# Base increments for the fallback path's semaphores, and first-use handling of the output buffers in the node update

A Trainium2 kernel in raw Bass, reviewed for correctness before it was run.

## The reference

~~~python
import numpy as np
import jax
import jax.numpy as jnp
def _softmax(x, axis=-1):
    return jax.nn.softmax(x, axis=axis)
def _gelu(x):
    return jax.nn.gelu(x, approximate=True)
def _silu(x):
    return jax.nn.silu(x)
def _sigmoid(x):
    return jax.nn.sigmoid(x)
def _layernorm(x, axis=-1, eps=1e-05):
    m = jnp.mean(x, axis=axis, keepdims=True)
    v = jnp.var(x, axis=axis, keepdims=True)
    return (x - m) / jnp.sqrt(v + eps)
def _scatter_add(tgt, idx, src, axis=0):
    return tgt.at[idx].add(src)
def _segment_sum(src, seg, n):
    return jax.ops.segment_sum(src, seg, n)
kernel_name = 'mk_gnn_resnorm_d1_gnn_r8_0dd9b1'
def setup_inputs(seed: int=0):
    np.random.seed(seed)
    _w = jnp.asarray
    def _rec_inputs():
        import jax
        import jax.numpy as jnp
        _gk = jax.random.key(seed)
        x = -0.000202 + 1 * jax.random.normal(jax.random.fold_in(_gk, 1), (12500, 128), jnp.float32)
        _s = jax.random.randint(jax.random.fold_in(_gk, 2), (100000,), 0, 12500, jnp.int32)
        _d = jax.random.randint(jax.random.fold_in(_gk, 3), (100000,), 0, 12500, jnp.int32)
        _loop = jnp.arange(12500, dtype=jnp.int32)
        src = jnp.concatenate([_s, _d, _loop])
        dst = jnp.concatenate([_d, _s, _loop])
        _o = jnp.argsort(dst, stable=True)
        src = src[_o]
        dst = dst[_o]
        edge_attr_128 = -5.16925e-05 + 1.00005 * jax.random.normal(jax.random.fold_in(_gk, 11), (212500, 128), jnp.float32)
        return (x, src, dst, edge_attr_128)
    x, src, dst, edge_attr_128 = _rec_inputs()
    def _L0_gnn_setup():
        import jax, jax.numpy as jnp
        import numpy as np
        N, E, D = (6250, 100000, 128)
        LN_EPS = 1e-05
        key = jax.random.key(seed)
        ks = jax.random.split(key, 8)
        x = jax.random.normal(ks[0], (N, D), dtype=jnp.float32)
        edge_index = jax.random.randint(ks[1], (2, E), 0, N, dtype=jnp.int64)
        edge_attr = jax.random.normal(ks[2], (E, D), dtype=jnp.float32)
        s_msg = 1.0 / np.sqrt(2 * D)
        s_upd = 1.0 / np.sqrt(2 * D)
        W_msg = jax.random.uniform(ks[3], (2 * D, D), jnp.float32, -s_msg, s_msg)
        b_msg = jax.random.uniform(ks[4], (D,), jnp.float32, -s_msg, s_msg)
        W_upd = jax.random.uniform(ks[5], (2 * D, D), jnp.float32, -s_upd, s_upd)
        b_upd = jax.random.uniform(ks[6], (D,), jnp.float32, -s_upd, s_upd)
        gamma = jnp.ones((D,), jnp.float32)
        beta = jnp.zeros((D,), jnp.float32)
        return {'x': x, 'edge_index': edge_index, 'edge_attr': edge_attr, 'W_msg': W_msg, 'b_msg': b_msg, 'W_upd': W_upd, 'b_upd': b_upd, 'gamma': gamma, 'beta': beta}
    _L0_gnn_all = _L0_gnn_setup()
    _L0_gnn_in = {k: v for k, v in _L0_gnn_all.items() if k in ('W_msg', 'b_msg', 'W_upd', 'b_upd', 'gamma', 'beta')}
    del _L0_gnn_all
    return {'x': x, 'src': src, 'dst': dst, 'edge_attr_128': edge_attr_128, 'L0_gnn_W_msg': _L0_gnn_in['W_msg'], 'L0_gnn_b_msg': _L0_gnn_in['b_msg'], 'L0_gnn_W_upd': _L0_gnn_in['W_upd'], 'L0_gnn_b_upd': _L0_gnn_in['b_upd'], 'L0_gnn_gamma': _L0_gnn_in['gamma'], 'L0_gnn_beta': _L0_gnn_in['beta']}
def reference(x, src, dst, edge_attr_128, L0_gnn_W_msg, L0_gnn_b_msg, L0_gnn_W_upd, L0_gnn_b_upd, L0_gnn_gamma, L0_gnn_beta):
    import jax
    import jax.numpy as jnp
    def _L0_gnn_ref(x, edge_index, edge_attr, W_msg, b_msg, W_upd, b_upd, gamma, beta):
        import jax, jax.numpy as jnp
        import numpy as np
        N, E, D = (6250, 100000, 128)
        LN_EPS = 1e-05
        src, dst = (edge_index[0], edge_index[1])
        n = x.shape[0]
        msg_in = jnp.concatenate([x[src], edge_attr], axis=-1)
        msg = jax.nn.relu(msg_in @ W_msg + b_msg)
        summed = jax.ops.segment_sum(msg, dst, num_segments=n)
        counts = jax.ops.segment_sum(jnp.ones((msg.shape[0],), x.dtype), dst, num_segments=n)
        mean_msg = summed / jnp.maximum(counts, 1.0)[:, None]
        h = jnp.concatenate([x, mean_msg], axis=-1) @ W_upd + b_upd
        mu = jnp.mean(h, axis=-1, keepdims=True)
        var = jnp.mean(jnp.square(h - mu), axis=-1, keepdims=True)
        h = (h - mu) * jax.lax.rsqrt(var + LN_EPS) * gamma + beta
        return jax.nn.relu(h + x)
    edge_index = jnp.stack([src, dst])
    x = _layernorm(x + _L0_gnn_ref(x, edge_index, edge_attr_128, L0_gnn_W_msg, L0_gnn_b_msg, L0_gnn_W_upd, L0_gnn_b_upd, L0_gnn_gamma, L0_gnn_beta), axis=-1)
    return x
_drawn_inputs = setup_inputs
def setup_inputs(seed=0):
    import zlib
    import numpy as np
    out = dict(_drawn_inputs(seed))
    spreads = {'L0_gnn_gamma': (1.0, 0.2), 'L0_gnn_beta': (0.0, 0.1)}
    factors = {'L0_gnn_b_msg': 6.934}
    for name, (base, spread) in spreads.items():
        noise = np.random.default_rng([zlib.crc32(name.encode()), seed]).standard_normal(out[name].shape)
        drawn = base * np.exp(spread * noise) if base else spread * noise
        out[name] = jnp.asarray(drawn.astype(out[name].dtype))
    for name, factor in factors.items():
        out[name] = (out[name] * factor).astype(out[name].dtype)
    return out
~~~

## The kernel before

This version passed the check below.

Parts that the change does not touch are left out, as marked.

~~~python
from contextlib import ExitStack
import concourse.bass as bass
from concourse import mybir
P = 128
TILES = 16
GROUP = 4
GROUPS = TILES // GROUP
BLOCK = TILES * P
RING = 2 * GROUPS
LAG = 2
WIDE = 512
YRING = 5
EARLY_BLOCKS = 3
EARLY = EARLY_BLOCKS * GROUPS
YBANKS = (4, 5, 6, 4, 5)
FIRST = 4
LISTED = 6
EPS = 1e-5
ALU = mybir.AluOpType
ACT = mybir.ActivationFunctionType
F32 = mybir.dt.float32
I32 = mybir.dt.int32
U32 = mybir.dt.uint32
BF16 = mybir.dt.bfloat16
AX = mybir.AxisListType
# ... lines 26 to 33 left out
def graph_layer(nc, xT, x_rows, edgesT, src_tiles, dst_tiles, dst_rows, w_msg, b_msg, w_upd, b_upd, gamma, beta,
                out, n_nodes, n_edges):
    NB, NT, NTILES, COLS, WINDOW = sizes(n_nodes, n_edges)
    F = w_msg.shape[1]
    REST = NTILES - (NB - LAG)
    STAGED = YRING * WIDE
    assert F == P and 0 < REST and REST * F <= 512 and COLS >= 4 * STAGED
    assert NB >= LISTED + 4 and (NB - FIRST) * TILES >= (GROUPS - 1) * GROUP * F
    NS = NB * GROUPS
    NWIDE = COLS // WIDE
    YGROUPS = COLS // WIDE
    y_dram = nc.dram_tensor("y_rows", [COLS, F], F32).ap()
    spans_dram = nc.dram_tensor("spans_of_blocks", [NB, 2 * GROUPS], I32).ap()
    with ExitStack() as ctx:
        def sb(name, shape, dt=F32):
            return ctx.enter_context(nc.sbuf_tensor(name, shape, dt))
        def sem(name):
            return ctx.enter_context(nc.semaphore(name))
# ... lines 52 to 100 left out
        RF, RN = REST * F, REST * NT
# ... lines 102 to 112 left out
        banks = ctx.enter_context(nc.psum_tensor("banks", [P, 8, 512], F32))
# ... lines 114 to 156 left out
        sqrt_done = sem("sqrt_done")
        out_stored = [sem(f"out_stored{k}") for k in range(2)]
        g_start = sem("g_start")
        g_edges_in = sem("g_edges_in")
        g_idx = sem("g_idx")
        g_gathered = sem("g_gathered")
        g_z = sem("g_z")
        g_added = sem("g_added")
        g_relu = sem("g_relu")
        g_dst = sem("g_dst")
        g_onehot = sem("g_onehot")
        g_used = sem("g_used")
        g_stats = [sem(f"g_stats{k}") for k in range(2)]
        g_acc = sem("g_acc")
        g_node_in = sem("g_node_in")
        g_stored = sem("g_stored")
        block = ctx.enter_context(nc.Block())
        CONSTS = 6
        PREP = 13
        STEPS = 11
        UPDATES = NB - LAG + 1
        def turn_bank(group):
            return 7 if group < GROUPS else 6 + group % 2
        def early_after(i, k):
            return {1: 0, 3: 1}[k] + 2 * (i - (YGROUPS // YRING - 2)) if k in (1, 3) else None
        def tiles_with_edges(group):
            return max(0, min(GROUP, -(-n_edges // P) - GROUP * group))
# ... lines 184 to 191 left out
        def _(sp):
# ... lines 193 to 203 left out
                    sp.dma_start(xT_in[:, k, :], xT[:, bass.ds((YRING * i + k) * WIDE, WIDE)]).then_inc(xt_in[k], 16)
                    store_y(i - 1, k)
            with sp.Fori(1, YGROUPS // YRING - 2) as i:
                y_round(i)
            sp.dma_start(edge_buf[:, 0, :], edgesT[0, :, :]).then_inc(edges_in[0], 16)
            for i in range(YGROUPS // YRING - 2, YGROUPS // YRING):
                y_round(i)
            for k in range(YRING):
                store_y(YGROUPS // YRING - 1, k)
            sp.dma_start(edge_buf[:, 1, :], edgesT[1, :, :]).then_inc(edges_in[1], 16)
            def fetch(i, half, least):
                b = block_of(i, half)
                sp.wait_ge(z_ready, GROUPS * (b - 2) + GROUPS)
                sp.dma_start(edge_buf[:, half, :], edgesT[b, :, :]).then_inc(edges_in[half], 16)
                if least > 1:
                    sp.wait_ge(upd_step, STEPS * (b - 3))
                    node_store(sp, b - 4, half, out_stored[half])
                node_load(sp, b - 2, half, node_in[half])
            fetch(1, 0, 1)
            fetch(1, 1, 1)
            with sp.Fori(2, NB // 2) as i:
                fetch(i, 0, 2)
                fetch(i, 1, 2)
            t0 = NB - LAG
            sp.dma_start(xT_last, xT[:, t0 * NT:NTILES * NT]).then_inc(last_in, 16)
            sp.dma_start(x_last[0:NT, :, :], x_rows[t0 * NT:NTILES * NT, :].rearrange("(t p) f -> p t f", p=NT))\
              .then_inc(last_in, 16)
            for t in (t0 - 2, t0 - 1):
                sp.wait_ge(upd_step, STEPS * (t + 1))
                node_store(sp, t, t % 2, out_stored[t % 2])
            sp.wait_ge(upd_step, STEPS * UPDATES)
            sp.dma_start(out[t0 * NT:NTILES * NT, :].rearrange("(t p) f -> p t f", p=NT), hid_last[0:NT, :, :])\
              .then_inc(last_stored, 16)
            for slot in range(2):
                sp.wait_ge(out_stored[slot], 16 * (t0 // 2))
            sp.wait_ge(last_stored, 16)
            broken = sp.value_load(violation[0:1, 0:1], min_val=0, max_val=1)
            with sp.If(broken != 0):
                with sp.Fori(0, NB) as b:
                    sp.wait_ge(g_start, 1)
                    sp.wait_ge(g_z, GROUPS * b)
                    sp.dma_start(edge_buf[:, 0, :], edgesT[b, :, :]).then_inc(g_edges_in, 16)
                with sp.Fori(0, NTILES) as t:
                    node_load(sp, t, 0, g_node_in)
                    sp.wait_ge(upd_step, STEPS * (t + UPDATES + 1))
                    node_store(sp, t, 0, g_stored)
                sp.wait_ge(g_stored, 16 * NTILES)
            with sp.Else():
                sp.nop()
        @block.scalar
        def _(act):
            act.dma_start(first_idx[:, :, :], src_tiles[:, 0:LISTED, :]).then_inc(first_in, 16)
            act.dma_start(dst_row[0:NB, :], dst_rows).then_inc(dstrow_in, 16)
            act.dma_start(bias_msg[:, :], b_msg.partition_broadcast(P)).then_inc(bias_in, 16)
            act.dma_start(dst_idx[:, 0:FIRST, :], dst_tiles[:, 0:FIRST, :]).then_inc(first_dst_in, 16)
            def zero(columns):
                act.activation(columns, zeros[:, :].to_broadcast([P, columns.shape[1]]), ACT.Copy).then_inc(acc_zeroed, 1)
            def turn_back(group):
                act.wait_ge(turned, group + 1)
                act.activation(early_turned[group], banks[:, turn_bank(group), :], ACT.Copy).then_inc(turned_back, 1)
            def square_root(n, which, tiles=1):
                act.wait_ge(moments_ready, 2 * n + which + 1)
                act.activation(stdev[0:NT, which, 0:tiles], moments[0:NT, which, 0:tiles, 1], ACT.Sqrt, bias=eps[0:NT, :])\
                   .then_inc(sqrt_done, 1)
            def relu(i, half, updates=True):
                b = block_of(i, half)
                for s in range(GROUPS):
                    act.wait_ge(added[GROUPS * half + s], i + 1)
                    act.activation(msg[:, s, :], msg[:, s, :], ACT.Relu).then_inc(relu_done, 1)
                    if s >= 2 and updates:
                        square_root(b - LAG, s - 2)
            act.wait_ge(const_made, CONSTS)
            zero(acc[:, 0, :])
            act.wait_ge(prep, PREP - 3)
            act.dma_start(spans_dram, found[0:NB, :]).then_inc(spans_out, 16)
            act.wait_ge(spans_out, 16)
            act.dma_start(spans[:, :, :].rearrange("p b g -> p (b g)"),
                          spans_dram.rearrange("(a b) g -> a (b g)", a=1).to_broadcast([P, NB * 2 * GROUPS]))\
               .then_inc(spans_in, 16)
            for group in range(GROUPS):
                turn_back(group)
            zero(acc[:, 1, 0:COLS - 2 * STAGED])
            relu(0, 0, updates=False)
            act.wait_ge(y_product, YGROUPS)
            zero(acc[:, 1, COLS - 2 * STAGED:COLS - STAGED])
            for group in range(GROUPS, EARLY):
                turn_back(group)
            for k in range(YRING):
                act.wait_ge(y_stored[k], 16 * (YGROUPS // YRING))
            act.dma_start(dst_idx[:, FIRST:NB, :], dst_tiles[:, FIRST:NB, :]).then_inc(dst_in, 16)
            act.dma_start(src_idx[:, :, :], src_tiles).then_inc(src_in, 16)
            act.dma_start(wu[:, :, :], w_upd.rearrange("(a p) n -> p a n", p=P)).then_inc(consts_in, 16)
            act.dma_start(bias_upd[:, :], b_upd.partition_broadcast(P)).then_inc(consts_in, 16)
            act.dma_start(gamma_b[:, :], gamma.partition_broadcast(P)).then_inc(consts_in, 16)
            act.dma_start(beta_b[:, :], beta.partition_broadcast(P)).then_inc(consts_in, 16)
            relu(0, 1, updates=False)
            relu(1, 0)
            relu(1, 1)
            with act.Fori(2, NB // 2) as i:
                relu(i, 0)
                relu(i, 1)
            square_root(UPDATES - 1, 0, REST)
            square_root(UPDATES - 1, 1, REST)
            act.wait_ge(prep, PREP)
            broken = act.value_load(violation[0:1, 0:1], min_val=0, max_val=1)
            with act.If(broken != 0):
                with act.Fori(0, NB) as b:
                    for s in range(GROUPS):
                        act.wait_ge(g_added, GROUPS * b + s + 1)
                        act.activation(msg[:, s, :], msg[:, s, :], ACT.Relu).then_inc(g_relu, 1)
                with act.Fori(0, NTILES) as t:
                    square_root(t + UPDATES, 0)
                    square_root(t + UPDATES, 1)
            with act.Else():
                act.nop()
        @block.gpsimd
        def _(pool):
            pool.iota(iota_i[:, :], [[1, WIDE]], base=0, channel_multiplier=0).then_inc(const_made, 1)
            pool.iota(done_nodes[:, :], [[0, 1]], base=NT * (1 - LAG), channel_multiplier=NT).then_inc(const_made, 1)
            pool.memset(ones[:, :], 1.0).then_inc(const_made, 1)
            pool.memset(eps[:, :], EPS).then_inc(const_made, 1)
            pool.memset(zeros[:, :], 0.0).then_inc(const_made, 1)
            pool.iota(ident_i, [[1, P]], base=0, channel_multiplier=-1).then_inc(const_made, 1)
            def gather(table, into, j, indices, tile, done):
                pool.indirect_dma_start(
                    into[:, j * F:(j + 1) * F], None, table,
                    bass.IndirectOffsetOnAxis(ap=indices[:, tile:tile + 1].bitcast(U32), axis=0)).then_inc(done, 16)
            def gather_block(n, half, group=None):
                for s in range(GROUPS):
                    slot = GROUPS * half + s
                    pool.wait_ge(y_stored[0], 16 * (YGROUPS // YRING))
                    pool.wait_ge(idx_ready[slot], n)
                    for j in range(GROUP if group is None else tiles_with_edges(group + s)):
                        gather(y_dram, rows[:, slot, :], j, gather_idx[:, half, :], GROUP * s + j, gathered[slot])
            def gather_listed(b, s):
                slot = GROUPS * (b % 2) + s
                for j in range(GROUP):
                    gather(y_dram, rows[:, slot, :], j, first_idx[:, b, :], GROUP * s + j, gathered[slot])
            pool.wait_ge(first_in, 16)
            for group in range(EARLY):
                if group == GROUPS:
                    pool.wait_ge(prep, 3)
                for j in range(GROUP):
                    gather(x_rows, early_rows[group], j, first_idx[:, group // GROUPS, :],
                           GROUP * (group % GROUPS) + j, early_in[group])
            for k in range(YRING):
                pool.wait_ge(y_stored[k], 16 * (YGROUPS // YRING))
# ... lines 351 to 353 left out
            for s in range(GROUPS):
                if s < GROUPS - 1:
                    pool.wait_ge(turned, 2 * GROUPS + s + 1)
                else:
                    pool.wait_ge(z_ready, EARLY)
                gather_listed(4, s)
# ... lines 360 to 377 left out
            with pool.Else():
                pool.nop()
        @block.tensor
        def _(pe):
            pe.wait_ge(wm_in, 16)
            def y_products(i, k, fresh=False):
                pe.wait_ge(xt_in[k], 16 * (i + 1))
                if not fresh:
                    pe.wait_ge(y_ready, YRING * i + k - 1)
                for j in range(GROUP):
                    product = pe.matmul(banks[:, YBANKS[k], j * F:(j + 1) * F], xT_in[:, k, j * P:(j + 1) * P],
                                        wm[:, 0, :], start=True, stop=True)
                product.then_inc(y_product, 1)
            def turn(group):
                pe.wait_ge(early_in[group], 16 * GROUP)
                if group > 0:
                    pe.wait_ge(turned_back, group if group < GROUPS else group - 1)
                for j in range(GROUP):
                    product = pe.transpose(banks[:, turn_bank(group), j * P:(j + 1) * P],
                                           early_rows[group][:, j * F:(j + 1) * F], ident[:, :])
                product.then_inc(turned, 1)
            def edge_products(s, edges, early=None):
                for j in range(GROUP):
                    tile = GROUP * s + j
                    z = zp[:, s, j * F:(j + 1) * F]
                    last = pe.matmul(z, edges[:, tile * P:(tile + 1) * P], wm[:, 1, :], start=True, stop=early is None)
                    if early is not None:
                        last = pe.matmul(z, early_turned[early][:, j * P:(j + 1) * P], wm[:, 0, :], start=False, stop=True)
                return last
            def window_sums(bank_sum, bank_count, s, hot, first=True, final=True):
                for j in range(GROUP):
                    pe.matmul(bank_sum, msg[:, s, j * F:(j + 1) * F], hot[:, j, :],
                              start=(first and j == 0), stop=(final and j == GROUP - 1), skip_group_check=True)
                for j in range(GROUP):
                    last = pe.matmul(bank_count, ones[:, :], hot[:, j, :].bitcast(BF16)[:, 1::2],
                                     start=(first and j == 0), stop=(final and j == GROUP - 1), skip_group_check=True)
                return last
            def sum_group(group, s, first=False):
                bank = s % 2
                pe.wait_ge(relu_done, group + 1)
                pe.wait_ge(onehot_ready, group + 1)
                if not first:
                    pe.wait_ge(acc_done, group - 1)
                window_sums(sums[:, bank, 0:WINDOW], sums[:, bank, WINDOW:2 * WINDOW], s, onehot[:, s, :, :])\
                    .then_inc(sums_ready, 1)
            def update(n, h_bank, x_t, mean_t, tiles, landed, landed_at):
                pe.wait_ge(landed, landed_at)
                for t in range(tiles):
                    nodes = slice(t * NT, (t + 1) * NT)
                    h = hp[0:NT, h_bank, t * F:(t + 1) * F]
                    pe.matmul(h, x_t[:, nodes], wu[:, 0, :], start=True, stop=False, skip_group_check=True)
                    if t == 0:
                        pe.wait_ge(upd_step, STEPS * n + 3)
                    last = pe.matmul(h, mean_t[:, nodes], wu[:, 1, :], start=False, stop=True, skip_group_check=True)
                last.then_inc(h_ready, 1)
            for k in range(YRING):
# ... lines 434 to 441 left out
            for i in range(YGROUPS // YRING - 2, YGROUPS // YRING):
                for k in range(YRING):
                    y_products(i, k)
                    group = early_after(i, k)
                    if group is not None:
                        pe.wait_ge(edges_in[0], 16)
                        pe.wait_ge(turned_back, group + 1)
                        edge_products(group, edge_buf[:, 0, :], early=group).then_inc(z_ready, 1)
            pe.wait_ge(y_ready, YGROUPS)
            for group in range(GROUPS, EARLY):
                turn(group)
                if group in (5, 7):
                    sum_group((group - 5) // 2, (group - 5) // 2, first=True)
            sum_group(2, 2)
            def run_block(i, half, early=False, updates=True):
                b = block_of(i, half)
                for s in range(GROUPS):
                    group = GROUPS * b + s
                    if s == 0:
                        pe.wait_ge(edges_in[half], 16 * (i + 1))
                    pe.wait_ge(added[GROUPS * (1 - half) + s], i + half)
                    if early:
                        pe.wait_ge(turned_back, group + 1)
                    edge_products(s, edge_buf[:, half, :], early=group if early else None).then_inc(z_ready, 1)
                    sum_group(group - 1, (s - 1) % GROUPS)
                    if s == 2 and updates:
                        if early:
                            pe.wait_ge(consts_in, 16 * 4)
                        update(b - LAG, half, xT_buf[:, half, :], meanT, 1, node_in[half], 32 * i)
            run_block(0, 1, early=True, updates=False)
            run_block(1, 0, early=True)
            run_block(1, 1)
            with pe.Fori(2, NB // 2) as i:
                run_block(i, 0)
                run_block(i, 1)
            sum_group(NS - 1, GROUPS - 1)
            update(UPDATES - 1, 0, xT_last, mean_last, REST, last_in, 32)
            broken = pe.value_load(violation[0:1, 0:1], min_val=0, max_val=1)
            with pe.If(broken != 0):
                with pe.Fori(0, NB) as b:
                    pe.wait_ge(g_edges_in, 16 * (b + 1))
                    for s in range(GROUPS):
                        pe.wait_ge(g_added, GROUPS * b)
                        edge_products(s, edge_buf[:, 0, :]).then_inc(g_z, 1)
                    with pe.Fori(0, NWIDE) as w:
                        pe.wait_ge(g_relu, GROUPS * (b + 1))
                        pe.wait_ge(g_acc, b * NWIDE + w)
                        for s in range(GROUPS):
                            pe.wait_ge(g_onehot, (b * NWIDE + w) * GROUPS + s + 1)
                            window_sums(sums[:, 0, :], sums[:, 1, :], s, wide_onehot, first=(s == 0),
                                        final=(s == GROUPS - 1)).then_inc(g_used, 1)
                with pe.Fori(0, NTILES) as t:
                    update(t + UPDATES, 0, xT_buf[:, 0, :], meanT, 1, g_node_in, 32 * (t + 1))
            with pe.Else():
                pe.nop()
        @block.vector
        def _(dve):
            step = [0]
            def prepared(ins):
                step[0] += 1
                ins.then_inc(prep, 1)
                dve.wait_ge(prep, step[0])
            def bias_y(i, k, peeled):
                dve.wait_ge(y_product, YRING * i + k + 1)
                if not peeled:
                    dve.wait_ge(y_stored[k], 16 * i)
                dve.tensor_tensor(y_out[:, k, :].rearrange("p (j f) -> p j f", f=F),
                                  banks[:, YBANKS[k], :].rearrange("p (j f) -> p j f", f=F),
                                  bias_msg[:, :].unsqueeze(1).to_broadcast([P, GROUP, F]), ALU.add).then_inc(y_ready, 1)
            dve.wait_ge(const_made, CONSTS)
            prepared(dve.tensor_copy(iota_f[:, :], iota_i[:, :]))
            prepared(dve.tensor_copy(done_f[:, :], done_nodes[:, :]))
            dve.tensor_scalar(ident[:, :], ident_i, 0.0, None, ALU.is_equal).then_inc(ident_made, 1)
            dve.wait_ge(bias_in, 16)
            bias_y(0, 0, True)
            dve.wait_ge(dstrow_in, 16)
            prepared(dve.tensor_copy(dst_f, dst_row[0:NB, :].rearrange("p (g e) -> p g e", g=GROUPS)))
            bias_y(0, 1, True)
            prepared(dve.tensor_reduce(least[0:NB, :], dst_f, AX.X, ALU.min))
            bias_y(0, 2, True)
            prepared(dve.tensor_reduce(most[0:NB, :], dst_f, AX.X, ALU.max))
            bias_y(0, 3, True)
            prepared(dve.tensor_scalar(late[0:NB, :], least[0:NB, :], -1.0, done_f[0:NB, 0:1], ALU.mult, ALU.add))
            prepared(dve.tensor_tensor(wide[0:NB, :], most[0:NB, :], least[0:NB, :], ALU.subtract))
            prepared(dve.scalar_tensor_tensor(wide[0:NB, :], wide[0:NB, :], float(1 - WINDOW), late[0:NB, :],
# ... lines 527 to 529 left out
            assert step[0] == PREP - 3
            bias_y(0, 4, True)
            with dve.Fori(1, YGROUPS // YRING - 2) as i:
                for k in range(YRING):
                    bias_y(i, k, False)
            def early_messages(slot, s):
                dve.tensor_tensor(msg[:, s, :].rearrange("p (j f) -> p j f", f=F),
# ... lines 537 to 539 left out
            for i in range(YGROUPS // YRING - 2, YGROUPS // YRING):
                for k in range(YRING):
                    bias_y(i, k, False)
                    group = early_after(i, k)
                    if group is not None:
                        dve.wait_ge(z_ready, group + 1)
                        early_messages(group, group)
# ... lines 547 to 556 left out
            assert step[0] == PREP
            def make_onehot(i, half, s, first=False):
                b = block_of(i, half)
                if not first:
                    dve.wait_ge(sums_ready, GROUPS * (b - 1) + s + 1)
                dve.tensor_tensor(onehot[:, s, :, :],
                                  iota_f[:, 0:WINDOW].unsqueeze(1).to_broadcast([P, GROUP, WINDOW]),
                                  dst_rel[:, b, s, :].unsqueeze(2).to_broadcast([P, GROUP, WINDOW]),
                                  ALU.is_equal).then_inc(onehot_ready, 1)
            def accumulate(group, s, base, first=False):
                dve.wait_ge(sums_ready, group + 1)
                if first:
                    dve.wait_ge(acc_zeroed, 3)
                    dve.wait_ge(y_out_zeroed, YRING)
                else:
                    dve.wait_ge(acc_done, group)
                dve.tensor_tensor(acc[:, :, bass.ds(base, WINDOW)], acc[:, :, bass.ds(base, WINDOW)],
# ... lines 574 to 577 left out
            def update_steps(n, t0, tiles, h_bank, x_t, xb, r, done, mean, inverse, stats_sems, stats_at):
# ... lines 579 to 604 left out
                    wait()
                    did(dve.reciprocal(inverse, inverse))
                    wait()
                    did(dve.tensor_tensor(mean, total, inverse, ALU.mult))
                def second(landed, landed_at):
                    dve.wait_ge(landed, landed_at)
                    did(dve.tensor_tensor(xb, x_t, each_row(beta_b), ALU.add))
                    dve.wait_ge(h_ready, n + 1)
                    did(dve.tensor_tensor(r, h, each_row(bias_upd), ALU.add))
                    moments_of(0)
                def third():
                    invert(0)
                    for t in range(tiles):
                        ins = dve.scalar_tensor_tensor(r[:, t, :], r[:, t, :], moments[0:NT, 0, t, 0:1], gamma_b[0:NT, :],
                                                       ALU.subtract, ALU.mult)
                    did(ins)
                    wait()
                    for t in range(tiles):
                        ins = dve.scalar_tensor_tensor(r[:, t, :], r[:, t, :], rstd[0:NT, 0, t:t + 1], xb[:, t, :],
                                                       ALU.mult, ALU.add)
                    did(ins)
                    wait()
                    did(dve.scalar_tensor_tensor(r, r, 0.0, x_t, ALU.max, ALU.add))
                    moments_of(1)
                def fourth(stored=None, stored_at=0):
                    invert(1)
                    wait()
                    if stored is not None:
                        dve.wait_ge(stored, stored_at)
                    for t in range(tiles):
                        ins = dve.tensor_scalar(done[:, t, :], r[:, t, :], moments[0:NT, 1, t, 0:1],
                                                rstd[0:NT, 1, t:t + 1], ALU.subtract, ALU.mult)
                    did(ins)
                    assert at[0] == STEPS, at[0]
                return first, second, third, fourth
            def update_tile(n, t, slot, stats_sems, stats_at):
                return update_steps(n, t, 1, slot, x_buf[:, slot, :, :], xbeta, hid, out_buf[:, slot, :, :],
                                    meanT[:, :], inv[:, :], stats_sems, stats_at)
            def run_block(i, half, early=False, updates=True, copies=True, final=False):
                b = block_of(i, half)
                if updates:
                    first, second, third, fourth = update_tile(b - LAG, b - LAG, half,
                                                               stats_ready[2 * half:2 * half + 2], i)
                for s in range(GROUPS):
                    group = GROUPS * b + s
                    slot = GROUPS * half + s
                    make_onehot(i, half, s)
                    if s == 1 and updates:
                        dve.wait_ge(acc_done, GROUPS * b)
                        first()
                    dve.wait_ge(z_ready, group + 1)
                    if not early:
                        blocks_before = i - 2 + half
                        tiles = tiles_with_edges(group) if final else GROUP
                        dve.wait_ge(gathered[slot], 16 * (GROUP * blocks_before + tiles))
                    if early:
                        early_messages(slot, s)
                    else:
                        dve.tensor_tensor(msg[:, s, :], zp[:, s, :], rows[:, slot, :], ALU.add).then_inc(added[slot], 1)
                    if copies:
                        tiles = slice(GROUP * s, GROUP * (s + 1))
                        dve.tensor_copy(gather_idx[:, half, tiles], src_idx[:, b + 2, tiles]).then_inc(idx_ready[slot], 1)
                    if s == 1 and updates:
                        dve.wait_ge(upd_step, STEPS * (b - LAG) + 3)
                    accumulate(group - 1, (s - 1) % GROUPS, base_of(b, s - 1) if s else base_of(b - 1, GROUPS - 1))
                    if s == 2 and updates:
                        if early:
                            dve.wait_ge(consts_in, 16 * 4)
                        second(node_in[half], 32 * i)
                    if s == 3 and updates:
                        third()
                        if final and half == 1:
                            accumulate(group, s % GROUPS, base_of(b, s))
                        fourth(out_stored[half], 16 * (i - 1))
            for s in range(GROUPS):
                make_onehot(0, 0, s, first=True)
            for k in range(YRING):
                dve.wait_ge(y_stored[k], 16 * (YGROUPS // YRING))
                dve.memset(y_out[:, k, :], 0.0).then_inc(y_out_zeroed, 1)
            for s in range(GROUPS - 1):
                accumulate(s, s, base_of(0, s), first=(s == 0))
            run_block(0, 1, early=True, updates=False, copies=False)
            run_block(1, 0, early=True, copies=False)
            run_block(1, 1, copies=False)
            dve.wait_ge(src_in, 16)
            dve.wait_ge(dst_in, 16)
            relative(FIRST, NB).then_inc(dst_rel_made, 1)
            dve.wait_ge(dst_rel_made, 1)
            with dve.Fori(2, NB // 2 - 1) as i:
                run_block(i, 0)
                run_block(i, 1)
            run_block(NB // 2 - 1, 0, copies=False, final=True)
            run_block(NB // 2 - 1, 1, copies=False, final=True)
            dve.wait_ge(acc_done, NS)
            first, second, third, fourth = update_steps(
                UPDATES - 1, NB - LAG, REST, 0, x_last, xbeta_last, hid_last, hid_last, mean_last, inv_last,
                last_stats, 1)
            first()
            second(last_in, 32)
            third()
            fourth()
            broken = dve.value_load(violation[0:1, 0:1], min_val=0, max_val=1)
            with dve.If(broken != 0):
                dve.wait_ge(upd_step, STEPS * UPDATES)
                dve.wait_ge(last_stored, 16)
                dve.memset(acc[:, :, :], 0.0).then_inc(g_start, 1)
                dve.wait_ge(g_start, 1)
                with dve.Fori(0, NB) as b:
                    dve.tensor_copy(gather_idx[:, 0, :], src_idx[:, b, :]).then_inc(g_idx, 1)
                    for s in range(GROUPS):
                        dve.wait_ge(g_z, GROUPS * b + s + 1)
                        dve.wait_ge(g_gathered, 16 * TILES * (b + 1))
                        dve.wait_ge(g_used, NWIDE * GROUPS * b)
                        dve.tensor_tensor(msg[:, s, :], zp[:, s, :], rows[:, s, :], ALU.add).then_inc(g_added, 1)
                    dve.tensor_copy(wide_dst[:, :], dst_idx[:, b, :]).then_inc(g_dst, 1)
                    with dve.Fori(0, NWIDE) as w:
                        dve.wait_ge(g_dst, b * (NWIDE + 1) + w + 1)
                        for s in range(GROUPS):
                            dve.wait_ge(g_used, (b * NWIDE + w) * GROUPS + s)
                            dve.tensor_tensor(wide_onehot,
                                              iota_f[:, :].unsqueeze(1).to_broadcast([P, GROUP, WIDE]),
                                              wide_dst[:, GROUP * s:GROUP * (s + 1)].unsqueeze(2)
                                              .to_broadcast([P, GROUP, WIDE]), ALU.is_equal).then_inc(g_onehot, 1)
                        dve.wait_ge(g_onehot, (b * NWIDE + w) * GROUPS + GROUPS)
                        dve.tensor_scalar(wide_dst[:, :], wide_dst[:, :], float(WIDE), None, ALU.subtract)\
                            .then_inc(g_dst, 1)
                        dve.wait_ge(g_used, (b * NWIDE + w) * GROUPS + GROUPS)
                        dve.wait_ge(g_acc, b * NWIDE + w)
                        dve.tensor_tensor(acc[:, :, bass.ds(w * WIDE, WIDE)], acc[:, :, bass.ds(w * WIDE, WIDE)],
                                          sums[:, :, :], ALU.add).then_inc(g_acc, 1)
                dve.wait_ge(g_acc, NB * NWIDE)
                with dve.Fori(1, NTILES + 1) as m:
                    t = m - 1
                    first, second, third, fourth = update_tile(t + UPDATES, t, 0, g_stats, m)
                    first()
                    second(g_node_in, 32 * m)
                    third()
                    fourth(g_stored, 16 * t)
            with dve.Else():
                dve.nop()
def kernel(x, src, dst, edge_attr_128, L0_gnn_W_msg, L0_gnn_b_msg, L0_gnn_W_upd, L0_gnn_b_upd, L0_gnn_gamma,
           L0_gnn_beta):
    import numpy as np
    import concourse.bacc as bacc
    from concourse.bass_utils import run_bass_kernel_spmd
    x, src, dst, edges = (np.asarray(a) for a in (x, src, dst, edge_attr_128))
    n, f = x.shape
    e = src.shape[0]
    NB, NT, NTILES, COLS, _ = sizes(n, e)
    xT = np.zeros((f, COLS), x.dtype)
    xT[:, :n] = x.T
    x_rows = np.zeros((NTILES * NT, f), x.dtype)
    x_rows[:n] = x
    edges_p = np.zeros((NB * BLOCK, f), edges.dtype)
    edges_p[:e] = edges
    src_p = np.zeros((NB * BLOCK,), src.dtype)
    src_p[:e] = src
    dst_p = np.full((NB * BLOCK,), n, dst.dtype)
    dst_p[:e] = dst
    arrays = {
        "xT": xT,
        "x_rows": x_rows,
        "edgesT": np.ascontiguousarray(edges_p.reshape(NB, BLOCK, f).transpose(0, 2, 1)),
        "src_tiles": np.ascontiguousarray(src_p.reshape(NB, TILES, P).transpose(2, 0, 1)),
        "dst_tiles": np.ascontiguousarray(dst_p.reshape(NB, TILES, P).transpose(2, 0, 1)),
        "dst_rows": dst_p.reshape(NB, BLOCK),
        "w_msg": np.asarray(L0_gnn_W_msg),
        "b_msg": np.asarray(L0_gnn_b_msg),
        "w_upd": np.asarray(L0_gnn_W_upd),
        "b_upd": np.asarray(L0_gnn_b_upd),
        "gamma": np.asarray(L0_gnn_gamma),
        "beta": np.asarray(L0_gnn_beta),
    }
    nc = bacc.Bacc("TRN2", target_bir_lowering=False, num_devices=1)
    args = [nc.dram_tensor(name, a.shape, mybir.dt.from_np(a.dtype), kind="ExternalInput").ap()
            for name, a in arrays.items()]
    out = nc.dram_tensor("out", (NTILES * NT, f), mybir.dt.float32, kind="ExternalOutput").ap()
# ... lines 782 to 785 left out
~~~

## The change

The change removes every wait whose target is zero on its first trip. In the fallback branch, each of `g_stored`, `g_z`, `g_used`, `g_added` and `g_acc` gets one opening increment from a `nop` on the engine that owns it, and every wait on it rises by the same amount. In the main path, the vector engine's first two node updates have no earlier store to wait for. A `stores=False` flag therefore makes `fourth()` skip that wait.

~~~diff
--- before.py
+++ after.py
@@ -238,17 +238,18 @@
                 sp.wait_ge(out_stored[slot], 16 * (t0 // 2))
             sp.wait_ge(last_stored, 16)
             broken = sp.value_load(violation[0:1, 0:1], min_val=0, max_val=1)
             with sp.If(broken != 0):
+                sp.nop().then_inc(g_stored, 16)
                 with sp.Fori(0, NB) as b:
                     sp.wait_ge(g_start, 1)
-                    sp.wait_ge(g_z, GROUPS * b)
+                    sp.wait_ge(g_z, GROUPS * b + 1)
                     sp.dma_start(edge_buf[:, 0, :], edgesT[b, :, :]).then_inc(g_edges_in, 16)
                 with sp.Fori(0, NTILES) as t:
                     node_load(sp, t, 0, g_node_in)
                     sp.wait_ge(upd_step, STEPS * (t + UPDATES + 1))
                     node_store(sp, t, 0, g_stored)
-                sp.wait_ge(g_stored, 16 * NTILES)
+                sp.wait_ge(g_stored, 16 * NTILES + 16)
             with sp.Else():
                 sp.nop()
         @block.scalar
         def _(act):
@@ -308,9 +309,9 @@
             broken = act.value_load(violation[0:1, 0:1], min_val=0, max_val=1)
             with act.If(broken != 0):
                 with act.Fori(0, NB) as b:
                     for s in range(GROUPS):
-                        act.wait_ge(g_added, GROUPS * b + s + 1)
+                        act.wait_ge(g_added, GROUPS * b + s + 2)
                         act.activation(msg[:, s, :], msg[:, s, :], ACT.Relu).then_inc(g_relu, 1)
                 with act.Fori(0, NTILES) as t:
                     square_root(t + UPDATES, 0)
                     square_root(t + UPDATES, 1)
@@ -477,16 +478,18 @@
             sum_group(NS - 1, GROUPS - 1)
             update(UPDATES - 1, 0, xT_last, mean_last, REST, last_in, 32)
             broken = pe.value_load(violation[0:1, 0:1], min_val=0, max_val=1)
             with pe.If(broken != 0):
+                pe.nop().then_inc(g_z, 1)
+                pe.nop().then_inc(g_used, 1)
                 with pe.Fori(0, NB) as b:
                     pe.wait_ge(g_edges_in, 16 * (b + 1))
                     for s in range(GROUPS):
-                        pe.wait_ge(g_added, GROUPS * b)
+                        pe.wait_ge(g_added, GROUPS * b + 1)
                         edge_products(s, edge_buf[:, 0, :]).then_inc(g_z, 1)
                     with pe.Fori(0, NWIDE) as w:
                         pe.wait_ge(g_relu, GROUPS * (b + 1))
-                        pe.wait_ge(g_acc, b * NWIDE + w)
+                        pe.wait_ge(g_acc, b * NWIDE + w + 1)
                         for s in range(GROUPS):
                             pe.wait_ge(g_onehot, (b * NWIDE + w) * GROUPS + s + 1)
                             window_sums(sums[:, 0, :], sums[:, 1, :], s, wide_onehot, first=(s == 0),
                                         final=(s == GROUPS - 1)).then_inc(g_used, 1)
@@ -639,9 +642,9 @@
                 return first, second, third, fourth
             def update_tile(n, t, slot, stats_sems, stats_at):
                 return update_steps(n, t, 1, slot, x_buf[:, slot, :, :], xbeta, hid, out_buf[:, slot, :, :],
                                     meanT[:, :], inv[:, :], stats_sems, stats_at)
-            def run_block(i, half, early=False, updates=True, copies=True, final=False):
+            def run_block(i, half, early=False, updates=True, stores=True, copies=True, final=False):
                 b = block_of(i, half)
                 if updates:
                     first, second, third, fourth = update_tile(b - LAG, b - LAG, half,
                                                                stats_ready[2 * half:2 * half + 2], i)
@@ -674,19 +677,22 @@
                     if s == 3 and updates:
                         third()
                         if final and half == 1:
                             accumulate(group, s % GROUPS, base_of(b, s))
-                        fourth(out_stored[half], 16 * (i - 1))
+                        if not stores:
+                            fourth()
+                        else:
+                            fourth(out_stored[half], 16 * (i - 1))
             for s in range(GROUPS):
                 make_onehot(0, 0, s, first=True)
             for k in range(YRING):
                 dve.wait_ge(y_stored[k], 16 * (YGROUPS // YRING))
                 dve.memset(y_out[:, k, :], 0.0).then_inc(y_out_zeroed, 1)
             for s in range(GROUPS - 1):
                 accumulate(s, s, base_of(0, s), first=(s == 0))
             run_block(0, 1, early=True, updates=False, copies=False)
-            run_block(1, 0, early=True, copies=False)
-            run_block(1, 1, copies=False)
+            run_block(1, 0, early=True, stores=False, copies=False)
+            run_block(1, 1, stores=False, copies=False)
             dve.wait_ge(src_in, 16)
             dve.wait_ge(dst_in, 16)
             relative(FIRST, NB).then_inc(dst_rel_made, 1)
             dve.wait_ge(dst_rel_made, 1)
@@ -704,43 +710,45 @@
             third()
             fourth()
             broken = dve.value_load(violation[0:1, 0:1], min_val=0, max_val=1)
             with dve.If(broken != 0):
+                dve.nop().then_inc(g_added, 1)
+                dve.nop().then_inc(g_acc, 1)
                 dve.wait_ge(upd_step, STEPS * UPDATES)
                 dve.wait_ge(last_stored, 16)
                 dve.memset(acc[:, :, :], 0.0).then_inc(g_start, 1)
                 dve.wait_ge(g_start, 1)
                 with dve.Fori(0, NB) as b:
                     dve.tensor_copy(gather_idx[:, 0, :], src_idx[:, b, :]).then_inc(g_idx, 1)
                     for s in range(GROUPS):
-                        dve.wait_ge(g_z, GROUPS * b + s + 1)
+                        dve.wait_ge(g_z, GROUPS * b + s + 2)
                         dve.wait_ge(g_gathered, 16 * TILES * (b + 1))
-                        dve.wait_ge(g_used, NWIDE * GROUPS * b)
+                        dve.wait_ge(g_used, NWIDE * GROUPS * b + 1)
                         dve.tensor_tensor(msg[:, s, :], zp[:, s, :], rows[:, s, :], ALU.add).then_inc(g_added, 1)
                     dve.tensor_copy(wide_dst[:, :], dst_idx[:, b, :]).then_inc(g_dst, 1)
                     with dve.Fori(0, NWIDE) as w:
                         dve.wait_ge(g_dst, b * (NWIDE + 1) + w + 1)
                         for s in range(GROUPS):
-                            dve.wait_ge(g_used, (b * NWIDE + w) * GROUPS + s)
+                            dve.wait_ge(g_used, (b * NWIDE + w) * GROUPS + s + 1)
                             dve.tensor_tensor(wide_onehot,
                                               iota_f[:, :].unsqueeze(1).to_broadcast([P, GROUP, WIDE]),
                                               wide_dst[:, GROUP * s:GROUP * (s + 1)].unsqueeze(2)
                                               .to_broadcast([P, GROUP, WIDE]), ALU.is_equal).then_inc(g_onehot, 1)
                         dve.wait_ge(g_onehot, (b * NWIDE + w) * GROUPS + GROUPS)
                         dve.tensor_scalar(wide_dst[:, :], wide_dst[:, :], float(WIDE), None, ALU.subtract)\
                             .then_inc(g_dst, 1)
-                        dve.wait_ge(g_used, (b * NWIDE + w) * GROUPS + GROUPS)
-                        dve.wait_ge(g_acc, b * NWIDE + w)
+                        dve.wait_ge(g_used, (b * NWIDE + w) * GROUPS + GROUPS + 1)
+                        dve.wait_ge(g_acc, b * NWIDE + w + 1)
                         dve.tensor_tensor(acc[:, :, bass.ds(w * WIDE, WIDE)], acc[:, :, bass.ds(w * WIDE, WIDE)],
                                           sums[:, :, :], ALU.add).then_inc(g_acc, 1)
-                dve.wait_ge(g_acc, NB * NWIDE)
+                dve.wait_ge(g_acc, NB * NWIDE + 1)
                 with dve.Fori(1, NTILES + 1) as m:
                     t = m - 1
                     first, second, third, fourth = update_tile(t + UPDATES, t, 0, g_stats, m)
                     first()
                     second(g_node_in, 32 * m)
                     third()
-                    fourth(g_stored, 16 * t)
+                    fourth(g_stored, 16 * t + 16)
             with dve.Else():
                 dve.nop()
 def kernel(x, src, dst, edge_attr_128, L0_gnn_W_msg, L0_gnn_b_msg, L0_gnn_W_upd, L0_gnn_b_upd, L0_gnn_gamma,
            L0_gnn_beta):
~~~

## The check

The check is the build for the chip, then a run in the instruction-level simulator with its race detector on. The run must end, and the outputs must be finite and agree with the reference within bounds. The ways it can end:

A. it passes
B. a data race: two accesses to the same memory (SBUF, PSUM or DRAM) that nothing orders, a PSUM bank conflict among them
C. a semaphore race: a wait that different increments can meet, or an increment or clear that is not ordered with a wait and can change what the wait sees
D. deadlock or hang: instructions wait on each other for ever, whether the build finds the cycle, the simulator stops, or the run times out
E. NaN or inf turns up in an output or on the way
F. wrong values: finite, but they differ from the reference by more than the check allows
G. a read of memory that was never written or still holds another tile's data, or an access out of bounds
H. the build refuses the kernel: no space, an operand or instruction that the hardware rules do not allow, or a check of the builder such as low-precision accumulation
I. the chip stops the program with an error

## The review, before the run

The changed code falls into two parts: what every run executes, and what runs only under `broken != 0`.

**Main path**
- Only the vector engine's `run_block` changes. `stores=True` is inserted before `copies`, and every call shown passes these flags by keyword, so no argument shifts. The tensor engine's `run_block` is a separate function.
- `run_block(1, 0, ...)` and `run_block(1, 1, ...)` used to call `fourth(out_stored[half], 16 * (i - 1))`. With i = 1 that waits for 0, which orders nothing. `fourth()` takes `stored=None` and skips the wait.
- These two calls write `out_buf` slots 0 and 1 for tiles 0 and 1, the first use of each slot. No earlier store is in flight.
- From i = 2, tile 2i+half-2 reuses the slot of tile 2i+half-4. That was store number i-1 of the slot, so `16 * (i - 1)` is still right. The `final=True` calls keep `stores=True`.
- `at[0] == STEPS` counts `did()` calls, and the skipped wait is not one of them.
- Stores by SP still wait on `upd_step`. Its counts are unchanged.

**Is the fallback entered?** Destinations are sorted, and 212500 edges over 12500 nodes is about 17 per node. A group of 512 edges therefore spans about 30 nodes. The body of the window test is partly out of view, but the change does not touch it. The branch choice is the same as in the version that passed. Most likely the `Else` side runs.

**Fallback counts, in case it is entered**
- `g_z`: the nop makes it 1, then each product adds 1. DVE needs product s of block b, which is 4b+s+2. SP needs all earlier blocks, which is 4b+1. Both match.
- `g_added`: the base is 1. ACT waits for 4b+s+2 and PE for 4b+1. Both match. At b = 0, PE is released by the nop alone, because DVE's first add needs `g_z` at 2.
- `g_used`: the base is 1. The `wide_onehot` reuse wait is (b·NWIDE+w)·4+s+1, the sums wait is that base plus 4+1, and the `msg` reuse wait is NWIDE·4·b+1. All are shifted.
- `g_acc`: the base is 1. PE and DVE wait for b·NWIDE+w+1, and the end wait is NB·NWIDE+1. All are shifted.
- `g_stored`: the base is 16. `fourth` waits for 16t+16, which is the nop plus t stores. The end wait is 16·NTILES+16. Store t cannot start until `upd_step` shows `fourth` for t finished, so the increments arrive in one order.
- No cycle appears. The nops come first in their branches and wait for nothing there.
- A nop's increment can fire before earlier engine work finishes. None of these first increments stands for completed work. SP's first edge load is still held by `g_start`, which follows `upd_step` and `last_stored`.

**Not visible.** The Pool fallback lines are omitted and unchanged. If Pool waited on `g_added` or `g_used`, it would now be released one increment early. The visible protocol does not need that. `g_idx` at b+1 is posted by DVE after its block b-1 loop, which waits on `g_used` and hence on every add of that block. The `rows` buffers are then free.

**Least trust.** `sp.nop().then_inc(g_stored, 16)` deserves the least. A sequencer instruction adds 16 to a semaphore that DMAs also increment. The Trainium skill's DMA page (DMA: Bandwidth & Descriptors) says to dedicate a semaphore to DMA and have it at zero at first DMA use. A strict builder could object even though the branch is not taken. Nothing in the code or pages shows such a build check, and the increment keeps to multiples of 16. `nop()` is already called on all these engines.

Shapes, layouts, PSUM banks and numerics are untouched.

Chances: A 89%, B 2%, C 2%, D 2%, E 0.5%, F 1%, G 0.5%, H 2.5%, I 0.5%.

Forecast: A

## The result

The version passed the check.

## Which parts matter

Each of these was run through the same check:

- the change without its part at lines 242 to 250 (from `with sp.Fori(0, NB) as b:`) of the kernel before: passed the check
- the change without its part at lines 708 to 717 (from `dve.wait_ge(upd_step, STEPS * UPDATES)`) of the kernel before: passed the check
- the change without its part at lines 723 to 742 (from `dve.wait_ge(g_used, (b * NWIDE + w) * GROUPS + s)`) of the kernel before: passed the check

## Why

The change does two things, and the check exercises only one of them.

**The fallback branch is not entered in this check.** The runs with a part left out decide this. The review had only inferred it, from about 17 edges per node.

- Without the SP part (lines 242 to 250), `sp.nop().then_inc(g_stored, 16)` is gone, but the vector engine still calls `fourth(g_stored, 16 * t + 16)`. At t = 0 the vector engine waits in `fourth` for `g_stored` at 16, ahead of its last step. SP waits for `STEPS * (t + UPDATES + 1)` on `upd_step`, ahead of `node_store`, and `assert at[0] == STEPS` places the last of those steps in `fourth`. Neither could move. That version passed.
- Without the part at lines 708 to 717, the base increment of `g_added` is gone and ACT still waits for `GROUPS * b + s + 2`. For b = 0 and s = 3 that is 5, while block 0 has only four adds. `g_relu` would stop at 3 and PE waits for 4, so PE makes no window sums. The vector engine then stops in the first `w` trip, before any add of block 1. That version passed too.
- Without the part at lines 723 to 742, the `wide_onehot` wait would be met one `window_sums` call early, and `fourth` one store early. That is an ordering fault rather than a certain hang. It passed as well.

So the pass says nothing about the new fallback counts. By reading, the visible ones agree; Pool's fallback lines are not shown. `g_z`, `g_used`, `g_added` and `g_acc` open at 1, `g_stored` opens at 16, and every visible wait on them rises by that amount. The `nop` lines come first in their branches, so no branch holds a wait in front of them. A run that takes the branch: not run.

**The main path keeps its order.** The two changed calls are `run_block(1, 0, early=True, stores=False, copies=False)` and `run_block(1, 1, stores=False, copies=False)`. Before, they reached `fourth(out_stored[half], 16 * (i - 1))` with i = 1, a wait for 0 that any value meets. Now `fourth()` has `stored=None`, and `if stored is not None` skips it.

Nothing needed that wait. SP's `fetch(1, 0, 1)` and `fetch(1, 1, 1)` fail `if least > 1`, so they store nothing. The first store of each slot comes at i = 2, in `fetch(i, 0, 2)` and `fetch(i, 1, 2)`, behind `sp.wait_ge(upd_step, STEPS * (b - 3))`. The vector engine's next write of the slot, at i = 2, still waits for 16, which is that one store. Each later trip adds one store and 16 to the wait.

**Small slips that would have broken it.** The new parameter stands before `copies`, so a positional caller would have shifted; the calls shown use keywords. This slip: not run.

**The build.** The whole change, with all five opening increments, was accepted. That includes an increment of 16 by a `nop` on a semaphore that DMAs also raise.

**What the evidence does not settle.** No run leaves out the `stores` part or the PE `nop` lines on their own. That the skipped wait was idle rests on reading the code. Nothing shown says whether the old zero-target waits caused trouble anywhere.

## On a chip

With these inputs the chip should follow the same main-path order, since the change removed only waits for zero there. Inputs that set `violation` would run fallback counts that no run here exercised. There `g_stored` stands at 16 before its first DMA, against the Trainium skill's DMA page (DMA: Bandwidth & Descriptors), which says a semaphore must be 0 at first DMA use; nothing shown tells what a chip does then.

## The review in hindsight

The forecast was right. The deciding step was the separation of "what every run executes, and what runs only under `broken != 0`", followed by working out that `16 * (i - 1)` is 0 at i = 1, so that dropping the wait changes no order.

The review put the untaken fallback as "most likely", from the spread of the sorted destinations. The runs with parts left out now support it: two of those versions would hang inside the branch, and both passed.

The visible fallback counts were worked through wait by wait, and they hold on reading. The distrust of `sp.nop().then_inc(g_stored, 16)` was fair as a build question, and the build accepted it. For the first use of the output slots the review stated that no earlier store is in flight. It could have quoted `fetch(1, 0, 1)` and `fetch(1, 1, 1)` with `if least > 1`, which closes that point for the code shown. This is a gap in the citation, not an error.

## What to carry to other kernels

When a change shifts semaphore counts inside a runtime branch, first find out whether the check enters that branch. Two versions with a part of such a change left out passed here where the code, if executed, would hang, so a pass was no evidence for the new counts. Check them by hand: the opening value, each increment, and every wait on each engine. A wait for zero can go without changing any order, but show from the code that the trip has nothing earlier to wait for, and that the next trip still waits for the first real increment.
